# Spare-slot token table: one-hot build moved to Pool, its matmuls given their own PSUM turns, and the ScalarE/VectorE batch order rearranged

A Trainium2 kernel in raw Bass, reviewed for correctness before it was run.

## The reference

~~~python
import numpy as np
import jax
import jax.numpy as jnp
def _softmax(x, axis=-1):
    return jax.nn.softmax(x, axis=axis)
def _gelu(x):
    return jax.nn.gelu(x, approximate=True)
def _silu(x):
    return jax.nn.silu(x)
def _sigmoid(x):
    return jax.nn.sigmoid(x)
def _layernorm(x, axis=-1, eps=1e-05):
    m = jnp.mean(x, axis=axis, keepdims=True)
    v = jnp.var(x, axis=axis, keepdims=True)
    return (x - m) / jnp.sqrt(v + eps)
def _scatter_add(tgt, idx, src, axis=0):
    return tgt.at[idx].add(src)
def _segment_sum(src, seg, n):
    return jax.ops.segment_sum(src, seg, n)
kernel_name = 'mk_xattn_ffn_d1_seqx_r4_78af33'
def setup_inputs(seed: int=0):
    np.random.seed(seed)
    _w = jnp.asarray
    def _rec_inputs():
        import jax
        import jax.numpy as jnp
        _rk = jax.random.key(seed)
        x = 0.5 + 0.2887 * jax.random.normal(jax.random.fold_in(_rk, 1), (4, 512, 512), jnp.float32)
        _lenS = 512 - jax.random.randint(jax.random.fold_in(_rk, 7), (4,), 0, max(1, 512 // 4) + 1, jnp.int32)
        _lenS2 = 512 - jax.random.randint(jax.random.fold_in(_rk, 8), (4,), 0, max(1, 512 // 4) + 1, jnp.int32)
        _ctx_512P = jax.random.normal(jax.random.fold_in(_rk, 11), (4, 16, 128), jnp.float32)
        _ctx_512c = jax.random.dirichlet(jax.random.fold_in(_rk, 511), 0.3 * jnp.ones((16,), jnp.float32), (4, 512))
        _ctx_512t = jnp.einsum('bsk,bkd->bsd', _ctx_512c, _ctx_512P)
        _ctx_512t = _ctx_512t * jax.lax.rsqrt(jnp.mean(jnp.square(_ctx_512t)) + 1e-12) * 0.953939
        ctx_512 = -0.000392918 + 0.999932 * (_ctx_512t + 0.3 * jax.random.normal(jax.random.fold_in(_rk, 611), (4, 512, 128), jnp.float32))
        return (x, ctx_512)
    x, ctx_512 = _rec_inputs()
    def _L0_xattn_setup():
        import jax, jax.numpy as jnp
        import numpy as np
        B, N, D = (16, 512, 128)
        H = 4
        TOP_K_RATIO = 0.3
        key = jax.random.key(seed)
        k1, k2, k3, k4 = jax.random.split(key, 4)
        h = jax.random.normal(k1, (B, N, D), dtype=jnp.float32)
        adj_raw = jax.random.uniform(k2, (B, N, N), dtype=jnp.float32)
        lim = 1.0 / np.sqrt(D)
        Wq = jax.random.uniform(k3, (D, D), minval=-lim, maxval=lim, dtype=jnp.float32)
        Wk = jax.random.uniform(k4, (D, D), minval=-lim, maxval=lim, dtype=jnp.float32)
        gamma_raw = jnp.float32(-0.85)
        return {'h': h, 'adj_raw': adj_raw, 'Wq': Wq, 'Wk': Wk, 'gamma_raw': gamma_raw}
    _L0_xattn_all = _L0_xattn_setup()
    _L0_xattn_in = {k: v for k, v in _L0_xattn_all.items() if k in ('Wq', 'Wk', 'gamma_raw')}
    del _L0_xattn_all
    def _L0_ffn_setup():
        import jax, jax.numpy as jnp
        import numpy as np
        E = 16
        K = 2
        D = 512
        I = 352
        CAP = 256
        VOCAB = 32320
        key = jax.random.key(seed)
        ks = jax.random.split(key, 11)
        B, S = (4, 256)
        sd = 1.0 / np.sqrt(D)
        si = 1.0 / np.sqrt(I)
        return {'x': jax.random.normal(ks[0], (B, S, D), jnp.float32), 'input_ids': jax.random.randint(ks[1], (B, S), 0, VOCAB, dtype=jnp.int64), 'gate_w': jax.random.normal(ks[2], (E, D), jnp.float32) * sd, 'gate_b': jax.random.normal(ks[3], (E,), jnp.float32) * 0.01, 'W1': jax.random.normal(ks[4], (E, I, D), jnp.float32) * sd, 'W3': jax.random.normal(ks[5], (E, I, D), jnp.float32) * sd, 'W2': jax.random.normal(ks[6], (E, D, I), jnp.float32) * si, 'Ws1': jax.random.normal(ks[7], (I, D), jnp.float32) * sd, 'Ws3': jax.random.normal(ks[8], (I, D), jnp.float32) * sd, 'Ws2': jax.random.normal(ks[9], (D, I), jnp.float32) * si}
    _L0_ffn_all = _L0_ffn_setup()
    _L0_ffn_in = {k: v for k, v in _L0_ffn_all.items() if k in ('input_ids', 'gate_w', 'gate_b', 'W1', 'W3', 'W2', 'Ws1', 'Ws3', 'Ws2')}
    del _L0_ffn_all
    return {'x': x, 'ctx_512': ctx_512, 'L0_xattn_Wq': _L0_xattn_in['Wq'], 'L0_xattn_Wk': _L0_xattn_in['Wk'], 'L0_xattn_gamma_raw': _L0_xattn_in['gamma_raw'], 'L0_ffn_input_ids': _L0_ffn_in['input_ids'], 'L0_ffn_gate_w': _L0_ffn_in['gate_w'], 'L0_ffn_gate_b': _L0_ffn_in['gate_b'], 'L0_ffn_W1': _L0_ffn_in['W1'], 'L0_ffn_W3': _L0_ffn_in['W3'], 'L0_ffn_W2': _L0_ffn_in['W2'], 'L0_ffn_Ws1': _L0_ffn_in['Ws1'], 'L0_ffn_Ws3': _L0_ffn_in['Ws3'], 'L0_ffn_Ws2': _L0_ffn_in['Ws2']}
def reference(x, ctx_512, L0_xattn_Wq, L0_xattn_Wk, L0_xattn_gamma_raw, L0_ffn_input_ids, L0_ffn_gate_w, L0_ffn_gate_b, L0_ffn_W1, L0_ffn_W3, L0_ffn_W2, L0_ffn_Ws1, L0_ffn_Ws3, L0_ffn_Ws2):
    import jax
    import jax.numpy as jnp
    def _L0_xattn_ref(h, adj_raw, Wq, Wk, gamma_raw):
        import jax, jax.numpy as jnp
        import numpy as np
        B, N, D = (16, 512, 128)
        H = 4
        TOP_K_RATIO = 0.3
        b, n, dm = h.shape
        d = dm // H
        Q = (h @ Wq.T).reshape(b, n, H, d).transpose(0, 2, 1, 3)
        K = (h @ Wk.T).reshape(b, n, H, d).transpose(0, 2, 1, 3)
        sim = jnp.einsum('bhnd,bhmd->bnm', Q, K) / (jnp.sqrt(jnp.float32(d)) * H)
        k = max(1, int(n * TOP_K_RATIO))
        topk_vals = jax.lax.top_k(sim, k)[0]
        threshold = topk_vals[:, :, -1:]
        sparse_mask = (sim >= threshold).astype(sim.dtype)
        A_learned = jax.nn.sigmoid(sim) * sparse_mask
        A_learned = (A_learned + jnp.swapaxes(A_learned, -1, -2)) * 0.5
        gamma = jax.nn.sigmoid(gamma_raw)
        return (1.0 - gamma) * adj_raw + gamma * A_learned
    def _L0_ffn_ref(x, input_ids, gate_w, gate_b, W1, W3, W2, Ws1, Ws3, Ws2):
        import jax, jax.numpy as jnp
        import numpy as np
        E = 16
        K = 2
        D = 512
        I = 352
        CAP = 256
        VOCAB = 32320
        shape = x.shape
        xt = x.reshape(-1, D)
        T = xt.shape[0]
        logits = xt.astype(jnp.float32) @ gate_w.astype(jnp.float32).T
        scores = jnp.sqrt(jax.nn.softplus(logits))
        _, idx = jax.lax.top_k(scores + gate_b, K)
        w = jnp.take_along_axis(scores, idx, axis=1)
        w = w / jnp.sum(w, axis=1, keepdims=True)
        e = idx.reshape(-1)
        onehot = jax.nn.one_hot(e, E, dtype=jnp.int32)
        pos = jnp.sum(onehot * (jnp.cumsum(onehot, axis=0) - 1), axis=1)
        valid = pos < CAP
        posc = jnp.where(valid, pos, 0)
        x_pairs = jnp.repeat(xt, K, axis=0)
        x_pairs = jnp.where(valid[:, None], x_pairs, 0.0)
        buf = jnp.zeros((E, CAP, D), xt.dtype).at[e, posc].add(x_pairs)
        g = jnp.einsum('ecd,eid->eci', buf, W1).astype(jnp.float32)
        u = jnp.einsum('ecd,eid->eci', buf, W3).astype(jnp.float32)
        h = (jax.nn.silu(g) * u).astype(xt.dtype)
        out = jnp.einsum('eci,edi->ecd', h, W2)
        y_pairs = out[e, posc] * (w.reshape(-1) * valid)[:, None]
        y = y_pairs.reshape(T, K, D).sum(axis=1)
        gs = jax.nn.silu((xt @ Ws1.T).astype(jnp.float32))
        us = (xt @ Ws3.T).astype(jnp.float32)
        shared = (gs * us).astype(xt.dtype) @ Ws2.T
        return (y + shared).astype(x.dtype).reshape(shape)
    x = x + _L0_xattn_ref(ctx_512, _layernorm(x, axis=-1), L0_xattn_Wq, L0_xattn_Wk, L0_xattn_gamma_raw)
    x = x + _L0_ffn_ref(_layernorm(x, axis=-1), L0_ffn_input_ids, L0_ffn_gate_w, L0_ffn_gate_b, L0_ffn_W1, L0_ffn_W3, L0_ffn_W2, L0_ffn_Ws1, L0_ffn_Ws3, L0_ffn_Ws2)
    return x
_drawn_inputs = setup_inputs
def setup_inputs(seed=0):
    import zlib
    import numpy as np
    out = dict(_drawn_inputs(seed))
    spreads = {}
    factors = {}
    for name, (base, spread) in spreads.items():
        noise = np.random.default_rng([zlib.crc32(name.encode()), seed]).standard_normal(out[name].shape)
        drawn = base * np.exp(spread * noise) if base else spread * noise
        out[name] = jnp.asarray(drawn.astype(out[name].dtype))
    for name, factor in factors.items():
        out[name] = (out[name] * factor).astype(out[name].dtype)
    return out
~~~

## The kernel before

This version passed the check below.

Parts that the change does not touch are left out, as marked.

~~~python
from contextlib import ExitStack
import numpy as np
import concourse.bass as bass
from concourse import mybir
ALU = mybir.AluOpType
ACT = mybir.ActivationFunctionType
AX_X = mybir.AxisListType.X
F32 = mybir.dt.float32
F32R = mybir.dt.float32r
BF16 = mybir.dt.bfloat16
I32 = mybir.dt.int32
U32 = mybir.dt.uint32
P = 128
EPS = 1e-5
HEADS = 4
TOP_K_RATIO = 0.3
CAP = 256
SEARCH_STEPS = 5
BIG = 1e30
class Count:
    def __init__(self):
        self.value = 0
# ... lines 23 to 25 left out
def bank_turns(batches):
    order = []
    def attn(b):
        order.extend([("t0", ("q", b)), ("t1", ("k", b))])
        order.extend((f"t{j % 2}", ("sim", b, j)) for j in range(4))
    attn(0)
    attn(1)
    order.extend((f"t{j % 2}", ("adjT", 0, j)) for j in range(4))
    for b in range(batches):
        order.extend((f"t{j % 2}", ("xT", b, j)) for j in range(4))
        if b:
            order.append(("s", ("table", b - 1)))
        order.extend([("s", ("gate", b)), ("s", ("logit", b))])
        if b + 2 < batches:
            attn(b + 2)
        if b + 1 < batches:
            order.extend((f"t{j % 2}", ("adjT", b + 1, j)) for j in range(4))
        order.append(("s", ("place", b)))
    order.append(("s", ("table", batches - 1)))
    seen, turns = {}, {}
    for bank, name in order:
        turns[name] = (bank, seen.get(bank, 0))
        seen[bank] = seen.get(bank, 0) + 1
    return turns, seen
def build(nc, x, ctxT, WqT, WkT, gamma_raw, gateT, gate_b, W1T, W3T, W2T, Ws1T, Ws3T, Ws2T, out):
    B, N, D = x.shape
    DC = ctxT.shape[1]
    E, _, DK, I = W1T.shape
    T = B * N
    NT = N // P
    TILES = T // P
    MI = -(-I // P)
    LAST = I - (MI - 1) * P
    HALVES = CAP // P
    COLS = E * HALVES
    KTH = max(1, int(N * TOP_K_RATIO))
    SHARED = T // CAP
    SIM_SCALE = 1.0 / (float(np.sqrt(np.float32(DC // HEADS))) * HEADS)
    Z_START, Z_LOW, Z_HIGH = 0.52, -0.3, 1.3
    COUNT_LOW, COUNT_HIGH, COUNT_AIM = 0.618 * N, 0.097 * N, KTH - 4.0
    BY_DVE = NT // 2
    SAMPLE = N // 2
# ... lines 68 to 70 left out
    xn_rows = nc.dram_tensor("xn_rows", [T, D], F32).ap()
    turns, fills = bank_turns(B)
    with ExitStack() as ctx:
        def sb(name, shape, dt=F32):
            return ctx.enter_context(nc.sbuf_tensor(name, shape, dt))
        def sem(name):
            return ctx.enter_context(nc.semaphore(name))
        bank = {n: ctx.enter_context(nc.psum_tensor(f"bank_{n}", [P, 512], F32)) for n in ("t0", "t1", "s")}
        gu_bank = [ctx.enter_context(nc.psum_tensor(f"gu_bank{m}", [P, 512], F32)) for m in range(MI)]
        y_bank = [ctx.enter_context(nc.psum_tensor(f"y_bank{a}", [P, D], F32)) for a in range(HALVES)]
# ... lines 81 to 183 left out
        consts_ready = sem("consts_ready")
        pads_ready = sem("pads_ready")
        gamma_ready, gate_hi_ready, gate_split = sem("gamma_ready"), sem("gate_hi_ready"), sem("gate_split")
        filled = {n: sem(f"filled_{n}") for n in bank}
        drained = {n: sem(f"drained_{n}") for n in bank}
        qk_ready = sem("qk_ready")
        sim_ready, tanh_ready = sem("sim_ready"), sem("tanh_ready")
        sim_stats, std_ready = sem("sim_stats"), sem("std_ready")
        sig_ready, adj_ready, adj_added = sem("sig_ready"), sem("adj_ready"), sem("adj_added")
        probe_ready, signs_ready = sem("probe_ready"), sem("signs_ready")
        x_stats = sem("x_stats")
        x1_stats, xn_ready, xn_stored = sem("x1_stats"), sem("xn_ready"), sem("xn_stored")
        soft_ready, score_ready, rough_ready = sem("soft_ready"), sem("score_ready"), sem("rough_ready")
        mask_ready, hot_ready, table_ready = sem("mask_ready"), sem("hot_ready"), sem("table_ready")
        logitT_ready = sem("logitT_ready")
        xT_hi_ready, xT_ready = sem("xT_hi_ready"), sem("xT_ready")
        gu_ready, silu_ready, u_ready = sem("gu_ready"), sem("silu_ready"), sem("u_ready")
        h_ready, h_hi_ready, h_split = sem("h_ready"), sem("h_hi_ready"), sem("h_split")
        y_ready, y_copied, y_added = sem("y_ready"), sem("y_copied"), sem("y_added")
        stored = [sem(f"stored{r}") for r in range(2)]
        gathered = [[sem(f"gathered{r}{a}") for a in range(HALVES)] for r in range(2)]
        scattered = sem("scattered")
        act_step, dve_step, pool_step = sem("act_step"), sem("dve_step"), sem("pool_step")
        block = ctx.enter_context(nc.Block())
        def tile(b, j):
            return NT * (b % 2) + j
        def rows_of(m):
            return P if m < MI - 1 else LAST
        def load_expert(sp, w1, w3, w2, free, count):
            for k, (dst, src, loaded) in enumerate(((w1_raw, w1, w1_loaded), (w3_raw, w3, w3_loaded))):
                if free is not None:
                    sp.wait_ge(free, count + k + 1)
                sp.dma_start(dst[:, :, :], src).then_inc(loaded, 16)
            if free is not None:
                sp.wait_ge(free, count + 3)
            sp.dma_start(w2_raw[:, 0:MI - 1, :],
                         w2[0:(MI - 1) * P, :].rearrange("(c p) d -> p c d", p=P)).then_inc(w2_loaded, 16)
# ... lines 221 to 264 left out
        def _(pe):
            def take(name):
                which, k = turns[name]
                if k:
                    pe.wait_ge(drained[which], k)
                return bank[which], filled[which]
            def attention(b):
                pe.wait_ge(ctx_loaded[b], 16)
                if b == 0:
                    pe.wait_ge(wq_loaded, 16)
                dst, done = take(("q", b))
                nc.tensor.matmul(dst[:, :], wq_sb[:, :], ctx_sb[:, b % 2, :], start=True, stop=True).then_inc(done, 1)
                if b == 0:
                    pe.wait_ge(wk_loaded, 16)
                dst, done = take(("k", b))
                nc.tensor.matmul(dst[:, :], wk_sb[:, :], ctx_sb[:, b % 2, :], start=True, stop=True).then_inc(done, 1)
                pe.wait_ge(qk_ready, 2 * (b + 1))
                for j in range(NT):
                    dst, done = take(("sim", b, j))
                    nc.tensor.matmul(dst[:, :], q_sb[:, j * P:(j + 1) * P], k_sb[:, :],
                                     start=True, stop=True).then_inc(done, 1)
            def turn_adjacency(b):
                pe.wait_ge(adj_ready, NT * (b + 1))
                for i in range(NT):
                    dst, done = take(("adjT", b, i))
                    for j in range(NT):
                        last = nc.tensor.transpose(dst[:, j * P:(j + 1) * P], adj[:, j, i * P:(i + 1) * P], ident[:, :])
                    last.then_inc(done, 1)
            def turn_rows(dst, src):
                for c in range(DK):
                    last = nc.tensor.transpose(dst[:, c * P:(c + 1) * P], src[:, c * P:(c + 1) * P], ident[:, :])
                return last
            def batch_rows(b):
                for j in range(NT):
                    pe.wait_ge(xn_ready, NT * b + j + 1)
                    dst, done = take(("xT", b, j))
                    turn_rows(dst, xn[:, j, :]).then_inc(done, 1)
            def three(dst, w, v, first, last):
                nc.tensor.matmul(dst, w[0], v[0], start=first, stop=False)
                nc.tensor.matmul(dst, w[0], v[1], start=False, stop=False)
                return nc.tensor.matmul(dst, w[1], v[0], start=False, stop=last)
            def gate(b):
                if b == 0:
                    pe.wait_ge(gate_split, 1)
                dst, done = take(("gate", b))
                for r in range(HALVES):
                    pe.wait_ge(xT_ready, NT * b + HALVES * (r + 1))
                    for c in range(DK):
                        last = three(dst[0:E, r * CAP:(r + 1) * CAP], (gate_hi[:, c, :], gate_lo[:, c, :]),
                                     (xT_hi[r][:, c, :], xT_lo[r][:, c, :]), c == 0, c == DK - 1)
                last.then_inc(done, 1)
            def turn_logits(b):
                pe.wait_ge(logitT_ready, b + 1)
                dst, done = take(("logit", b))
                for j in range(NT):
                    last = nc.tensor.transpose(dst[:, j * E:(j + 1) * E], logitT[:, j * P:(j + 1) * P],
                                               ident[0:E, 0:E])
                last.then_inc(done, 1)
            def places(b):
                pe.wait_ge(mask_ready, b + 1)
                dst, done = take(("place", b))
                nc.tensor.matmul(dst[:, 0:NT * E], upper[:, :], mask[:, :, :], start=True, stop=False)
                nc.tensor.matmul(dst[:, 0:NT * E], ones[:, :], before[:, 0:NT, :],
                                 start=False, stop=True).then_inc(done, 1)
            def slot_table(b):
                pe.wait_ge(hot_ready, b + 1)
                dst, done = take(("table", b))
                if b == 0:
                    for a in range(HALVES):
                        for e in range(E):
                            for h in range(HALVES):
                                at = (3 + a) * COLS + HALVES * e + h
                                nc.tensor.matmul(dst[:, at:at + 1], spare_hot[:, a, e, h * P:(h + 1) * P],
                                                 token_id16[:, a:a + 1], start=True, stop=True)
                for k in range(2):
                    for j in range(NT):
                        last = nc.tensor.matmul(dst[:, 0:3 * COLS], row_hot[:, k, j, :], col_hot[:, :, k, j, :],
                                                start=(k == j == 0), stop=(k == 1 and j == NT - 1))
                last.then_inc(done, 1)
            def gate_up(n, r, s, chunks=range(MI)):
                pe.wait_ge(xT_ready, HALVES * n + HALVES)
                for m in chunks:
                    rows = slice(m * P, m * P + rows_of(m))
                    for hi, lo, at in ((w1_hi[s], w1_lo[s], 0), (w3_hi[s], w3_lo[s], CAP)):
                        for c in range(DK):
                            last = three(gu_bank[m][0:rows_of(m), at:at + CAP], (hi[:, c, rows], lo[:, c, rows]),
                                         (xT_hi[r][:, c, :], xT_lo[r][:, c, :]), c == 0, c == DK - 1)
                    last.then_inc(gu_ready, 1)
            def down(n, s):
                for m in range(MI):
                    pe.wait_ge(h_split, MI * n + m + 1)
                    rows = slice(0, rows_of(m))
                    for a in range(HALVES):
                        if m == 0:
                            if not isinstance(n, int) or n > 0:
                                pe.wait_ge(y_copied, HALVES * n - HALVES + a + 1)
                        tokens = slice(a * P, a * P + P)
                        last = three(y_bank[a][:, :], (hidden_hi[rows, m, tokens], hidden_lo[rows, m, tokens]),
                                     (w2_hi[s][rows, m, :], w2_lo[s][rows, m, :]), m == 0, m == MI - 1)
                        if m == MI - 1:
                            last.then_inc(y_ready, 1)
            def expert_rows(n, r, count):
                for a in range(HALVES):
                    pe.wait_ge(gathered[r][a], 16 * count)
                    pe.wait_ge(drained[f"t{a}"], fills[f"t{a}"] + (n - SHARED))
                    turn_rows(bank[f"t{a}"], x_slots[r][:, a, :]).then_inc(filled[f"t{a}"], 1)
            def expert(i, r, more):
                n = SHARED + 2 * i + r
                e = 2 * i + r
                pe.wait_ge(w_split, 3 * e + 2)
                gate_up(n, r, r)
                if more:
                    expert_rows(n + 1, 1 - r, i + 1 + r)
                pe.wait_ge(w_split, 3 * e + 3)
                down(n, r)
            pe.wait_ge(consts_ready, 1)
            attention(0)
            attention(1)
            turn_adjacency(0)
            for b in range(B):
# ... lines 385 to 388 left out
                if b == 0:
                    pe.wait_ge(shared_split, 2)
                gate_up(2 * b, 0, 1, range(1))
                turn_logits(b)
                gate_up(2 * b, 0, 1, range(1, MI))
                if b == 0:
                    pe.wait_ge(shared_split, 3)
                down(2 * b, 1)
                if b + 2 < B:
                    attention(b + 2)
                if b + 1 < B:
                    turn_adjacency(b + 1)
                    gate_up(2 * b + 1, 1, 1)
                    places(b)
                    down(2 * b + 1, 1)
            gate_up(SHARED - 1, 1, 1, range(1))
            places(B - 1)
            gate_up(SHARED - 1, 1, 1, range(1, MI))
            slot_table(B - 1)
            down(SHARED - 1, 1)
            expert_rows(SHARED, 0, 1)
            with pe.Fori(0, E // 2 - 1) as i:
                expert(i, 0, True)
                expert(i, 1, True)
            expert(E // 2 - 1, 0, True)
            expert(E // 2 - 1, 1, False)
        @block.scalar
        def _(act):
            steps = Count()
            def chained(ins):
                ins.then_inc(act_step, 1)
                act.wait_ge(act_step, steps.up())
            def given(name):
                which, k = turns[name]
                act.wait_ge(filled[which], k + 1)
                return bank[which], drained[which]
            def attention(b):
                for name, dst, scale in (("q", q_sb, SIM_SCALE), ("k", k_sb, 1.0)):
                    src, free = given((name, b))
                    nc.scalar.activation(dst[:, :], src[:, :], ACT.Copy, scale=scale).then_inc(qk_ready, 1)
                    free_after(free)
                for j in range(NT):
                    if b >= 2:
                        act.wait_ge(adj_ready, NT * (b - 1))
                    src, free = given(("sim", b, j))
                    nc.scalar.activation(sim[b % 2][:, j, :], src[:, :], ACT.Copy).then_inc(sim_ready, 1)
                    free_after(free)
            def tanhs(b):
# ... lines 437 to 439 left out
                nc.scalar.activation(adj[:, :, :], sim[b % 2][:, :, :], ACT.Tanh, scale=0.5).then_inc(tanh_ready, 1)
            def free_after(free):
                act.drain().then_inc(free, 1)
            def silu(n, m):
                rows = rows_of(m)
# ... lines 445 to 453 left out
            def hidden_high(n, m):
                act.wait_ge(h_ready, MI * n + m + 1)
                rows = rows_of(m)
                nc.scalar.activation(hidden_hi[0:rows, m, :], hidden[0:rows, m, :], ACT.Copy).then_inc(h_hi_ready, 1)
            def weight_high(k, s, count, ready):
                raw, hi, _ = weight_parts(s)[k]
                act.wait_ge((w1_loaded, w3_loaded, w2_loaded)[k], (32 if k == 2 else 16) * count)
                nc.scalar.activation(hi[:, :, :], raw[:, :, :], ACT.Copy).then_inc(ready, 1)
            def result(n):
# ... lines 463 to 467 left out
            def row_sums(b, k):
# ... lines 469 to 476 left out
                if k == 1:
                    act.sem_inc(x_stats, 1)
            def count(b, k):
                act.wait_ge(probe_ready, SEARCH_STEPS * b + k + 1)
                for j in range(BY_DVE, NT):
# ... lines 482 to 499 left out
            attention(0)
            count(0, 0)
            tanhs(0)
            count(0, 1)
            act.wait_ge(pads_ready, 1)
            row_sums(0, 0)
            count(0, 2)
            row_sums(0, 1)
            count(0, 3)
            weight_high(0, 1, 1, shared_hi_ready)
            count(0, 4)
            attention(1)
            weight_high(1, 1, 1, shared_hi_ready)
            weight_high(2, 1, 1, shared_hi_ready)
            for b in range(B):
                more = b + 1 < B
                if more:
                    count(b + 1, 0)
                else:
                    for k in range(3):
                        weight_high(k, 0, 2, w_hi_ready)
                batch_rows_high(b, (0, 1))
                if more:
                    count(b + 1, 1)
                batch_rows_high(b, (2, 3))
                if more:
                    count(b + 1, 2)
                    row_sums(b + 1, 0)
                src, free = given(("gate", b))
                chained(nc.scalar.activation(logitT[:, :], src[0:E, :], ACT.Copy))
                act.sem_inc(free, 1)
                act.sem_inc(logitT_ready, 1)
                if more:
                    count(b + 1, 3)
                hidden_values(2 * b, 0)
                src, free = given(("logit", b))
                if b:
                    act.wait_ge(mask_ready, b)
                chained(nc.scalar.activation(logit[:, :, :], src[:, 0:NT * E].rearrange("p (j e) -> p j e", j=NT),
                                             ACT.Copy))
                act.sem_inc(free, 1)
                if more:
                    count(b + 1, 4)
                hidden_values(2 * b, 1)
# ... lines 544 to 552 left out
                    attention(b + 2)
                chained(nc.scalar.activation(soft[:, :, :], logit[:, :, :], ACT.Abs))
                chained(nc.scalar.activation(soft[:, :, :], soft[:, :, :], ACT.Exp, scale=-1.0))
                nc.scalar.activation(soft[:, :, :], soft[:, :, :], ACT.Ln, bias=1.0).then_inc(soft_ready, 1)
                act.wait_ge(score_ready, b + 1)
                chained(nc.scalar.activation(rough[:, :, :], score[:, :, :], ACT.Ln))
                nc.scalar.activation(rough[:, :, :], rough[:, :, :], ACT.Exp, scale=0.5).then_inc(rough_ready, 1)
                result(2 * b)
                for m in range(MI):
                    hidden_values(2 * b + 1, m)
                    if m:
                        hidden_high(2 * b + 1, m - 1)
                hidden_high(2 * b + 1, MI - 1)
                result(2 * b + 1)
            def rows_high(n, r):
                for a in range(HALVES):
                    act.wait_ge(filled[f"t{a}"], fills[f"t{a}"] + (n - SHARED) + 1)
                    nc.scalar.activation(xT_hi[r][:, :, a * P:(a + 1) * P],
                                         bank[f"t{a}"][:, :].rearrange("p (c t) -> p c t", c=DK),
                                         ACT.Copy).then_inc(xT_hi_ready, 1)
            def expert(i, r, more=True):
                n = SHARED + 2 * i + r
                e = 2 * i + r
                if more:
                    weight_high(0, 1 - r, e + 3, w_hi_ready)
                act.wait_ge(gu_ready, MI * n + 1)
                silu(n, 0)
# ... lines 580 to 597 left out
                for a in range(HALVES):
                    act.wait_ge(y_ready, HALVES * n + a + 1)
                    nc.scalar.activation(y_sb[r][:, a, :], y_bank[a][:, :], ACT.Copy,
                                         scale=table[:, 1, bass.ds(HALVES * (2 * i + r) + a, 1)]).then_inc(y_copied, 1)
            rows_high(SHARED, 0)
            expert(0, 0)
# ... lines 604 to 610 left out
        def _(dve):
# ... lines 612 to 617 left out
            def chained(ins):
                after(mark(ins))
            def given(name):
                which, k = turns[name]
                dve.wait_ge(filled[which], k + 1)
                return bank[which], drained[which]
            def stats(rows, mv, done):
                for j in range(NT):
                    last = nc.vector.bn_stats(bn[:, j, :], rows(j))
# ... lines 627 to 788 left out
            def place_tokens(b):
# ... lines 790 to 808 left out
                tokens = token_id[:, NT * b:NT * b + NT]
                nc.vector.tensor_tensor(col_hot[:, 0], col_hot[:, 2],
                                        tokens.unsqueeze(1).unsqueeze(3).to_broadcast(each), ALU.mult)
                last = nc.vector.tensor_tensor(col_hot[:, 1], col_hot[:, 2],
                                               weight[:, :, :].unsqueeze(3).to_broadcast(each), ALU.mult)
                if b == 0:
                    for a in range(HALVES):
                        chained(nc.vector.tensor_scalar(spare[:, a, :], place[:, a, :], token_id[:, a:a + 1],
                                                        float(CAP - 1), ALU.subtract, ALU.add))
                        chained(nc.vector.scalar_tensor_tensor(out=spare[:, a, :], in0=mask[:, a, :],
                                                               scalar=float(2 * CAP), in1=spare[:, a, :],
                                                               op0=ALU.mult, op1=ALU.add))
                        for e in range(E):
                            last = nc.vector.tensor_scalar(spare_hot[:, a, e, :], iota_slot[:, :],
                                                           spare[:, a, e:e + 1], None, ALU.is_equal)
                chained(last)
                dve.sem_inc(hot_ready, 1)
            def add_table(b):
                src, free = given(("table", b))
                got = src[:, 0:3 * COLS].rearrange("p (v c) -> p v c", v=3)
                if b == 0:
                    nc.vector.tensor_copy(table[:, :, :], got)
                    chained(nc.vector.tensor_copy(spare_tab[:, :], src[:, 3 * COLS:4 * COLS]))
                    chained(nc.vector.tensor_tensor(spare_tab[:, :], spare_tab[:, :], src[:, 4 * COLS:5 * COLS], ALU.add))
                else:
                    chained(nc.vector.tensor_tensor(table[:, :, :], table[:, :, :], got, ALU.add))
                dve.sem_inc(free, 1)
            def rows_low(which, count, dst, free):
                dve.wait_ge(xT_hi_ready, count)
                hi, lo = dst
                nc.vector.tensor_tensor(lo, which[:, :].rearrange("p (c t) -> p c t", c=DK), hi.bitcast(F32),
                                        ALU.subtract).then_inc(xT_ready, 1)
                dve.drain().then_inc(free, 1)
            def batch_rows_low(b, tiles):
                for j in tiles:
                    src, free = given(("xT", b, j))
                    at = slice((j % 2) * P, (j % 2 + 1) * P)
                    rows_low(src, NT * b + j + 1, (xT_hi[j // 2][:, :, at], xT_lo[j // 2][:, :, at]), free)
            def weight_low(k, s, count):
                raw, hi, lo = weight_parts(s)[k]
                dve.wait_ge(w_hi_ready, count)
                nc.vector.tensor_tensor(lo[:, :, :], raw[:, :, :], hi[:, :, :].bitcast(F32),
                                        ALU.subtract).then_inc(w_split, 1)
# ... lines 852 to 857 left out
            for b in range(B):
                more = b + 1 < B
                threshold(b)
                adjacency(b)
                if more:
                    prepare(b + 1)
                if b:
                    choose(b - 1)
                residual(b)
                if more:
                    start(b + 1)
                    search(b + 1, 0)
                else:
                    for k in range(3):
                        weight_low(k, 0, k + 1)
                if b:
                    place_tokens(b - 1)
                batch_rows_low(b, (0, 1))
                if more:
                    search(b + 1, 1)
                if b:
                    add_table(b - 1)
                batch_rows_low(b, (2, 3))
                if more:
                    search(b + 1, 2)
                    search(b + 1, 3)
                    search(b + 1, 4)
            choose(B - 1)
            place_tokens(B - 1)
            add_table(B - 1)
            chained(nc.vector.tensor_scalar(table[:, 2, :], table[:, 2, :], -1.0, 1.0, ALU.mult, ALU.add))
            chained(nc.vector.tensor_tensor(spare_tab[:, :], spare_tab[:, :], table[:, 2, :], ALU.mult))
            nc.vector.tensor_tensor(slot_token[:, :], spare_tab[:, :], table[:, 0, :], ALU.add).then_inc(table_ready, 1)
            def slot_rows_low(n, r):
                for a in range(HALVES):
                    at = slice(a * P, (a + 1) * P)
                    rows_low(bank[f"t{a}"], HALVES * n + a + 1, (xT_hi[r][:, :, at], xT_lo[r][:, :, at]),
                             drained[f"t{a}"])
            def product(n, m):
                rows = rows_of(m)
# ... lines 898 to 900 left out
            def hidden_low(n, m):
                rows = rows_of(m)
                dve.wait_ge(h_hi_ready, MI * n + m + 1)
                nc.vector.tensor_tensor(hidden_lo[0:rows, m, :], hidden[0:rows, m, :],
                                        hidden_hi[0:rows, m, :].bitcast(F32), ALU.subtract).then_inc(h_split, 1)
            def expert(i, r, more):
                n = SHARED + 2 * i + r
                e = 2 * i + r
# ... lines 909 to 929 left out
        def _(pool):
            steps = Count()
            def chained(ins):
                ins.then_inc(pool_step, 1)
                pool.wait_ge(pool_step, steps.up())
            chained(nc.gpsimd.memset(ones[:, :], 1.0))
            chained(nc.gpsimd.affine_select(out=ident[:, :], in_=ones[:, :], compare_op=ALU.is_equal, fill=0.0,
# ... lines 937 to 952 left out
            def shared_low():
                for k, (raw, hi, lo) in enumerate(weight_parts(1)):
                    pool.wait_ge(shared_hi_ready, k + 1)
                    nc.gpsimd.tensor_tensor(lo[:, :, :], raw[:, :, :], hi[:, :, :].bitcast(F32),
                                            ALU.subtract).then_inc(shared_split, 1)
            def spread(b):
                pool.wait_ge(sim_stats, b + 1)
                nc.gpsimd.tensor_tensor(std_s[:, :], mv_s[:, :, 1], half_power[:, 0:NT], ALU.pow).then_inc(std_ready, 1)
            def sigmoids(b):
                if b == 0:
                    pool.wait_ge(gamma_ready, 1)
                pool.wait_ge(tanh_ready, b + 1)
                nc.gpsimd.tensor_scalar(adj[:, :, :], adj[:, :, :], 1.0, gamma_c[:, 3:4],
                                        ALU.add, ALU.mult).then_inc(sig_ready, 1)
# ... lines 967 to 969 left out
            def base(b):
                pool.wait_ge(x_stats, b + 1)
                chained(nc.gpsimd.tensor_scalar(x_var[:, :], x_moment[:, 1, :], 1.0 / D, 0.0, ALU.mult, ALU.add))
                rstd(x_var[:, :])
# ... lines 974 to 981 left out
            def add_adjacency(b):
                for j in range(NT):
                    t = tile(b, j)
                    pool.wait_ge(adj_ready, NT * b + j + 1)
                    nc.gpsimd.tensor_tensor(x_sb[:, t, :], x_sb[:, t, :], adj[:, j, :],
                                            ALU.add).then_inc(adj_added, 1)
            def normed(b):
                pool.wait_ge(x1_stats, b + 1)
                if b:
                    pool.wait_ge(xn_stored, 16 * b)
                rstd(mv_y[:, :, 1])
                chained(nc.gpsimd.tensor_tensor(ln_add[:, :], mv_y[:, :, 0], ln_a[:, :], ALU.mult))
                chained(nc.gpsimd.tensor_scalar(ln_add[:, :], ln_add[:, :], -1.0, 0.0, ALU.mult, ALU.add))
                for j in range(NT):
                    nc.gpsimd.tensor_scalar(xn[:, j, :], x_sb[:, tile(b, j), :], ln_a[:, j:j + 1],
                                            ln_add[:, j:j + 1], ALU.mult, ALU.add).then_inc(xn_ready, 1)
                pool.wait_ge(xn_ready, NT * (b + 1))
            def scores(b):
                pool.wait_ge(soft_ready, b + 1)
                if b:
                    pool.wait_ge(mask_ready, b)
                chained(nc.gpsimd.tensor_scalar(score[:, :, :], logit[:, :, :], 0.0, 1e-30, ALU.max, ALU.add))
                chained(nc.gpsimd.tensor_tensor(score[:, :, :], score[:, :, :], soft[:, :, :], ALU.add))
                pool.sem_inc(score_ready, 1)
            def hidden_values(n):
                def low(m):
                    rows = rows_of(m)
                    pool.wait_ge(h_hi_ready, MI * n + m + 1)
                    nc.gpsimd.tensor_tensor(hidden_lo[0:rows, m, :], hidden[0:rows, m, :],
                                            hidden_hi[0:rows, m, :].bitcast(F32), ALU.subtract).then_inc(h_split, 1)
                for m in range(MI):
                    rows = rows_of(m)
                    pool.wait_ge(u_ready, MI * n + m + 1)
                    pool.wait_ge(silu_ready, MI * n + m + 1)
                    nc.gpsimd.tensor_tensor(hidden[0:rows, m, :], silu_g[0:rows, m, :], up_u[0:rows, m, :],
                                            ALU.mult).then_inc(h_ready, 1)
                    if m:
                        low(m - 1)
                low(MI - 1)
            def add_residual(n):
                b, half = n // 2, n % 2
                for a in range(HALVES):
                    pool.wait_ge(y_copied, HALVES * n + a + 1)
                    nc.gpsimd.tensor_tensor(y_sb[half][:, a, :], y_sb[half][:, a, :],
                                            x_sb[:, tile(b, HALVES * half + a), :], ALU.add).then_inc(y_added, 1)
            def gather(e):
                r = e % 2
                for a in range(HALVES):
                    if e >= 2:
                        pool.wait_ge(filled[f"t{a}"], fills[f"t{a}"] + e - 1)
                    at = HALVES * e + a
                    nc.gpsimd.indirect_dma_start(
                        out=x_slots[r][:, a, :], out_offset=None, in_=xn_rows[:, :],
                        in_offset=bass.IndirectOffsetOnAxis(ap=slot_token[:, at:at + 1], axis=0),
                    ).then_inc(gathered[r][a], 16)
            def scatter(e):
                for a in range(HALVES):
                    at = HALVES * e + a
                    pool.wait_ge(y_copied, HALVES * (SHARED + e) + a + 1)
                    if at:
                        pool.wait_ge(scattered, 16 * at)
                    nc.gpsimd.indirect_dma_start(
                        out=out_rows[:, :], out_offset=bass.IndirectOffsetOnAxis(ap=slot_token[:, at:at + 1], axis=0),
                        in_=y_sb[e % 2][:, a, :], in_offset=None, compute_op=ALU.add,
                    ).then_inc(scattered, 16)
            pool.wait_ge(gate_hi_ready, 1)
            nc.gpsimd.tensor_tensor(gate_lo[:, :, :], gate_sb[:, :, :], gate_hi[:, :, :].bitcast(F32),
                                    ALU.subtract).then_inc(gate_split, 1)
# ... lines 1050 to 1056 left out
            for b in range(B):
# ... lines 1058 to 1063 left out
                add_residual(2 * b)
                if more:
                    add_adjacency(b + 1)
                if b + 2 < B:
                    spread(b + 2)
                hidden_values(2 * b + 1)
                if more:
                    normed(b + 1)
                else:
                    pool.wait_ge(table_ready, 1)
                    pool.wait_ge(xn_stored, 16 * B)
                    gather(0)
                    gather(1)
                add_residual(2 * b + 1)
            for r in range(2):
                pool.wait_ge(stored[r], 16 * (SHARED // 2))
            for e in range(E):
                if e + 2 < E:
                    gather(e + 2)
                scatter(e)
_OUT = (4, 512, 512)
def kernel(x, ctx_512, L0_xattn_Wq, L0_xattn_Wk, L0_xattn_gamma_raw, L0_ffn_input_ids, L0_ffn_gate_w, L0_ffn_gate_b,
           L0_ffn_W1, L0_ffn_W3, L0_ffn_W2, L0_ffn_Ws1, L0_ffn_Ws3, L0_ffn_Ws2):
    import concourse.bacc as _bacc
    from concourse.bass_utils import run_bass_kernel_spmd as _run
    def by_rows(w):
        w = np.swapaxes(np.asarray(w), -1, -2)
# ... lines 1091 to 1109 left out
    for name, a in laid.items():
        a = np.ascontiguousarray(a)
        arrays[f"in_{name}"] = a
        args.append(nc.dram_tensor(f"in_{name}", a.shape, mybir.dt.from_np(a.dtype), kind="ExternalInput").ap())
    args.append(nc.dram_tensor("out_0", _OUT, F32, kind="ExternalOutput").ap())
# ... lines 1115 to 1118 left out
~~~

## The change

The change takes the spare-slot work out of batch 0's critical path. VectorE now computes only the spare slot numbers, Pool expands them into `spare_hot`, and TensorE multiplies them by the token ids in two separate turns of bank `s`, which VectorE folds into `spare_tab` during batches 2 and 3. The first search count of batches 2 and 3 moves earlier on ScalarE, into the second FFN half of batches 0 and 1. The first expert's weight split moves behind the last batch's row split.

~~~diff
--- before.py
+++ after.py
@@ -40,8 +40,10 @@
             attn(b + 2)
         if b + 1 < batches:
             order.extend((f"t{j % 2}", ("adjT", b + 1, j)) for j in range(4))
         order.append(("s", ("place", b)))
+        if 1 <= b <= 2:
+            order.append(("s", ("spare", b - 1)))
     order.append(("s", ("table", batches - 1)))
     seen, turns = {}, {}
     for bank, name in order:
         turns[name] = (bank, seen.get(bank, 0))
@@ -194,8 +196,9 @@
         x_stats = sem("x_stats")
         x1_stats, xn_ready, xn_stored = sem("x1_stats"), sem("xn_ready"), sem("xn_stored")
         soft_ready, score_ready, rough_ready = sem("soft_ready"), sem("score_ready"), sem("rough_ready")
         mask_ready, hot_ready, table_ready = sem("mask_ready"), sem("hot_ready"), sem("table_ready")
+        spare_ready, spare_hot_ready = sem("spare_ready"), sem("spare_hot_ready")
         logitT_ready = sem("logitT_ready")
         xT_hi_ready, xT_ready = sem("xT_hi_ready"), sem("xT_ready")
         gu_ready, silu_ready, u_ready = sem("gu_ready"), sem("silu_ready"), sem("u_ready")
         h_ready, h_hi_ready, h_split = sem("h_ready"), sem("h_hi_ready"), sem("h_split")
@@ -325,18 +328,20 @@
                 dst, done = take(("place", b))
                 nc.tensor.matmul(dst[:, 0:NT * E], upper[:, :], mask[:, :, :], start=True, stop=False)
                 nc.tensor.matmul(dst[:, 0:NT * E], ones[:, :], before[:, 0:NT, :],
                                  start=False, stop=True).then_inc(done, 1)
+            def spare_tokens(a):
+                pe.wait_ge(spare_hot_ready, a + 1)
+                dst, done = take(("spare", a))
+                for e in range(E):
+                    for h in range(HALVES):
+                        at = HALVES * e + h
+                        last = nc.tensor.matmul(dst[:, at:at + 1], spare_hot[:, a, e, h * P:(h + 1) * P],
+                                                token_id16[:, a:a + 1], start=True, stop=True)
+                last.then_inc(done, 1)
             def slot_table(b):
                 pe.wait_ge(hot_ready, b + 1)
                 dst, done = take(("table", b))
-                if b == 0:
-                    for a in range(HALVES):
-                        for e in range(E):
-                            for h in range(HALVES):
-                                at = (3 + a) * COLS + HALVES * e + h
-                                nc.tensor.matmul(dst[:, at:at + 1], spare_hot[:, a, e, h * P:(h + 1) * P],
-                                                 token_id16[:, a:a + 1], start=True, stop=True)
                 for k in range(2):
                     for j in range(NT):
                         last = nc.tensor.matmul(dst[:, 0:3 * COLS], row_hot[:, k, j, :], col_hot[:, :, k, j, :],
                                                 start=(k == j == 0), stop=(k == 1 and j == NT - 1))
@@ -400,8 +405,10 @@
                     turn_adjacency(b + 1)
                     gate_up(2 * b + 1, 1, 1)
                     places(b)
                     down(2 * b + 1, 1)
+                    if b:
+                        spare_tokens(b - 1)
             gate_up(SHARED - 1, 1, 1, range(1))
             places(B - 1)
             gate_up(SHARED - 1, 1, 1, range(1, MI))
             slot_table(B - 1)
@@ -510,22 +517,21 @@
             count(0, 4)
             attention(1)
             weight_high(1, 1, 1, shared_hi_ready)
             weight_high(2, 1, 1, shared_hi_ready)
+            count(1, 0)
             for b in range(B):
                 more = b + 1 < B
-                if more:
-                    count(b + 1, 0)
+                batch_rows_high(b, (0, 1))
+                if more:
+                    count(b + 1, 1)
+                batch_rows_high(b, (2, 3))
+                if more:
+                    count(b + 1, 2)
+                    row_sums(b + 1, 0)
                 else:
                     for k in range(3):
                         weight_high(k, 0, 2, w_hi_ready)
-                batch_rows_high(b, (0, 1))
-                if more:
-                    count(b + 1, 1)
-                batch_rows_high(b, (2, 3))
-                if more:
-                    count(b + 1, 2)
-                    row_sums(b + 1, 0)
                 src, free = given(("gate", b))
                 chained(nc.scalar.activation(logitT[:, :], src[0:E, :], ACT.Copy))
                 act.sem_inc(free, 1)
                 act.sem_inc(logitT_ready, 1)
@@ -561,8 +567,10 @@
                 for m in range(MI):
                     hidden_values(2 * b + 1, m)
                     if m:
                         hidden_high(2 * b + 1, m - 1)
+                    if m == 1 and b + 2 < B:
+                        count(b + 2, 0)
                 hidden_high(2 * b + 1, MI - 1)
                 result(2 * b + 1)
             def rows_high(n, r):
                 for a in range(HALVES):
@@ -817,20 +825,23 @@
                                                         float(CAP - 1), ALU.subtract, ALU.add))
                         chained(nc.vector.scalar_tensor_tensor(out=spare[:, a, :], in0=mask[:, a, :],
                                                                scalar=float(2 * CAP), in1=spare[:, a, :],
                                                                op0=ALU.mult, op1=ALU.add))
-                        for e in range(E):
-                            last = nc.vector.tensor_scalar(spare_hot[:, a, e, :], iota_slot[:, :],
-                                                           spare[:, a, e:e + 1], None, ALU.is_equal)
+                    dve.sem_inc(spare_ready, 1)
                 chained(last)
                 dve.sem_inc(hot_ready, 1)
+            def add_spare(a):
+                src, free = given(("spare", a))
+                if a == 0:
+                    chained(nc.vector.tensor_copy(spare_tab[:, :], src[:, 0:COLS]))
+                else:
+                    chained(nc.vector.tensor_tensor(spare_tab[:, :], spare_tab[:, :], src[:, 0:COLS], ALU.add))
+                dve.sem_inc(free, 1)
             def add_table(b):
                 src, free = given(("table", b))
                 got = src[:, 0:3 * COLS].rearrange("p (v c) -> p v c", v=3)
                 if b == 0:
-                    nc.vector.tensor_copy(table[:, :, :], got)
-                    chained(nc.vector.tensor_copy(spare_tab[:, :], src[:, 3 * COLS:4 * COLS]))
-                    chained(nc.vector.tensor_tensor(spare_tab[:, :], spare_tab[:, :], src[:, 4 * COLS:5 * COLS], ALU.add))
+                    chained(nc.vector.tensor_copy(table[:, :, :], got))
                 else:
                     chained(nc.vector.tensor_tensor(table[:, :, :], table[:, :, :], got, ALU.add))
                 dve.sem_inc(free, 1)
             def rows_low(which, count, dst, free):
@@ -866,13 +877,12 @@
                 residual(b)
                 if more:
                     start(b + 1)
                     search(b + 1, 0)
-                else:
-                    for k in range(3):
-                        weight_low(k, 0, k + 1)
                 if b:
                     place_tokens(b - 1)
+                if b > 1:
+                    add_spare(b - 2)
                 batch_rows_low(b, (0, 1))
                 if more:
                     search(b + 1, 1)
                 if b:
@@ -881,8 +891,11 @@
                 if more:
                     search(b + 1, 2)
                     search(b + 1, 3)
                     search(b + 1, 4)
+                else:
+                    for k in range(3):
+                        weight_low(k, 0, k + 1)
             choose(B - 1)
             place_tokens(B - 1)
             add_table(B - 1)
             chained(nc.vector.tensor_scalar(table[:, 2, :], table[:, 2, :], -1.0, 1.0, ALU.mult, ALU.add))
@@ -1023,8 +1036,14 @@
                 for a in range(HALVES):
                     pool.wait_ge(y_copied, HALVES * n + a + 1)
                     nc.gpsimd.tensor_tensor(y_sb[half][:, a, :], y_sb[half][:, a, :],
                                             x_sb[:, tile(b, HALVES * half + a), :], ALU.add).then_inc(y_added, 1)
+            def spare_slots(a):
+                pool.wait_ge(spare_ready, 1)
+                for e in range(E):
+                    last = nc.gpsimd.tensor_scalar(spare_hot[:, a, e, :], iota_slot[:, :],
+                                                   spare[:, a, e:e + 1], 1.0, ALU.is_equal, ALU.mult)
+                last.then_inc(spare_hot_ready, 1)
             def gather(e):
                 r = e % 2
                 for a in range(HALVES):
                     if e >= 2:
@@ -1074,8 +1093,10 @@
                     pool.wait_ge(xn_stored, 16 * B)
                     gather(0)
                     gather(1)
                 add_residual(2 * b + 1)
+                if b < HALVES:
+                    spare_slots(b)
             for r in range(2):
                 pool.wait_ge(stored[r], 16 * (SHARED // 2))
             for e in range(E):
                 if e + 2 < E:
~~~

## The check

The check is the build for the chip, then a run in the instruction-level simulator with its race detector on. The run must end, and the outputs must be finite and agree with the reference within bounds. The ways it can end:

A. it passes
B. a data race: two accesses to the same memory (SBUF, PSUM or DRAM) that nothing orders, a PSUM bank conflict among them
C. a semaphore race: a wait that different increments can meet, or an increment or clear that is not ordered with a wait and can change what the wait sees
D. deadlock or hang: instructions wait on each other for ever, whether the build finds the cycle, the simulator stops, or the run times out
E. NaN or inf turns up in an output or on the way
F. wrong values: finite, but they differ from the reference by more than the check allows
G. a read of memory that was never written or still holds another tile's data, or an access out of bounds
H. the build refuses the kernel: no space, an operand or instruction that the hardware rules do not allow, or a check of the builder such as low-precision accumulation
I. the chip stops the program with an error

## The review, before the run

**Turns of bank `s`.** The new list gives gate0, logit0, place0 | table0, gate1, logit1, place1, spare0 | table1, gate2, logit2, place2, spare1 | table2, gate3, logit3, place3 | table3. The visible PE calls follow that order: `spare_tokens(b - 1)` comes after `places(b)` for b=1,2. VectorE drains place1, spare0, table1 and then place2, spare1, table2, as its calls `place_tokens`, `add_spare`, `add_table` run. Safe.

**Deadlock, PE.** At the end of PE trip 1, spare0 waits for place1 to be drained, which happens in VectorE trip 2 after `search(3, 0)`. That search needs ScalarE's `count(3, 0)`, now in ScalarE trip 1 at m==1. `turn_adjacency(2)`, `attention(3)` and `gate_up(3, ...)` are already issued by then. No cycle.

**Deadlock, ScalarE.** `count(b + 2, 0)` waits for `start(b+2)` in VectorE trip b+1. This needs `add_adjacency(b+1)` and `spread(b+2)`, both ahead of Pool's `hidden_values(2b+1)`, and `rough_ready`, which ScalarE has already signalled. No cycle. Counts (1,0), (2,0) and (3,0) each occur once.

**Deadlock, Pool.** `spare_slots(0)` ends Pool trip 0 and waits for `place_tokens(0)` in VectorE trip 1. The Pool work that needs is already issued. Safe.

**Weight split.** `weight_high` and `weight_low` move together behind the last row split, with the same counts 1 to 3. Safe.

**`spare_hot` and `spare_tab`.** Pool writes each half of `spare_hot` once, and PE waits for `spare_hot_ready` a+1. `spare_tab` is copied at a=0 and added to at a=1, both chained. The Pool compare followed by multiply by 1.0 keeps the 0/1 values. Safe.

**Least trust: the tail of `place_tokens(0)`.** The old loop over `e` did more than build `spare_hot`. It rebound `last` to the newest VectorE instruction before `chained(last)`. With the loop gone, `last` for b==0 is still `nc.vector.tensor_tensor(col_hot[:, 1], ...)`, issued before the four chained `spare` operations.

`chained` is `after(mark(ins))`. Going by its Pool and ScalarE twins, it attaches `dve_step += 1` to the given instruction and waits for the next number of a Python counter. The late `chained(last)` therefore puts an increment on an instruction that runs earlier than those already numbered.

Let the counter stand at S. In machine order:
- `col_hot[:, 1]` completes: S+1.
- The first `spare[:, 0]` operation (A0) increments to S+2, but the wait behind it asks for S+1.
- The `scalar_tensor_tensor` on `spare[:, 0]` (B0) increments to S+3, and its wait asks for S+2.
- A1 increments to S+4 and waits for S+3. B1 increments to S+5 and waits for S+4.
- `dve.sem_inc(spare_ready, 1)` follows. Only then comes the wait for S+5.

Each of the four waits behind A0, B0, A1 and B1 is one short. The wait after A0 is met by `col_hot[:, 1]` alone, so B0 reads `in1=spare[:, a, :]` while nothing shows that A0's write has landed. A1 and B1 repeat this.

`spare_ready` also fires with B1 possibly in flight, so by itself it does not order Pool's `spare[:, a, e:e + 1]` for a=1 behind its writer.

The Trainium skill page "VectorE: DVE Perf Modes" says the drain between VectorE operations does not make a same-engine read-after-write safe. The `chained` wait was the only protection. For b>0 `last` is still the newest instruction, and after S+5 the counter agrees again, so only this stretch is exposed.

The increments come from one in-order engine, so their order is not ambiguous. The visible fault is the unordered access to `spare`, rather than a semaphore race or a hang.

Chances: A 4%, B 81%, C 7%, D 2%, E 1%, F 2%, G 1%, H 2%, I 0%.

Forecast: B

## The result

The version failed with a data race.

~~~text
RaceCondition: Single-core race (core 0)
READ(spare) without proper synchronization with prior op WRITE(spare) which is DVE instruction #305, but this READ is only synchronized with DVE instructions through #304.
Prior Instruction I-3469 : DVE TensorScalarPtr out=[dt.float32@spare_set:[[32, 128], [1, 16]]] in=[dt.float32@place_set:[[64, 128], [1, 16]], dt.float32@token_id_set:[[16, 128], [1, 1]], 255] op0=AluOpType.subtract reverse0=False op1=AluOpType.add reverse1=False apply_transpose=False is_tensor_scalar_addr=False is_scalar_tensor_tensor=False is_tensor_tensor_scan=False negate_second_output=False  update:S[dve_step]++1
Current Instruction I-3471 : DVE TensorScalarPtr wait:S[dve_step]>=194 out=[dt.float32@spare_set:[[32, 128], [1, 16]]] in=[dt.float32@mask_set:[[64, 128], [1, 16]], 512, dt.float32@spare_set:[[32, 128], [1, 16]]] op0=AluOpType.mult reverse0=False op1=AluOpType.add reverse1=False apply_transpose=False is_tensor_scalar_addr=False is_scalar_tensor_tensor=True is_tensor_tensor_scan=False negate_second_output=False  update:S[dve_step]++1
~~~

## The repair

A later version passed the same check. Against the failing version:

~~~diff
--- before.py
+++ after.py
@@ -813,28 +813,28 @@
                 each = [P, 2, NT, COLS]
                 last = nc.vector.tensor_tensor(col_hot[:, 2], iota_row[:, 0:COLS].unsqueeze(1).unsqueeze(1).to_broadcast(each),
                                                column[:, :, :].unsqueeze(3).to_broadcast(each), ALU.is_equal)
                 chained(last)
                 tokens = token_id[:, NT * b:NT * b + NT]
                 nc.vector.tensor_tensor(col_hot[:, 0], col_hot[:, 2],
                                         tokens.unsqueeze(1).unsqueeze(3).to_broadcast(each), ALU.mult)
                 last = nc.vector.tensor_tensor(col_hot[:, 1], col_hot[:, 2],
                                                weight[:, :, :].unsqueeze(3).to_broadcast(each), ALU.mult)
+                chained(last)
+                dve.sem_inc(hot_ready, 1)
                 if b == 0:
                     for a in range(HALVES):
                         chained(nc.vector.tensor_scalar(spare[:, a, :], place[:, a, :], token_id[:, a:a + 1],
                                                         float(CAP - 1), ALU.subtract, ALU.add))
                         chained(nc.vector.scalar_tensor_tensor(out=spare[:, a, :], in0=mask[:, a, :],
                                                                scalar=float(2 * CAP), in1=spare[:, a, :],
                                                                op0=ALU.mult, op1=ALU.add))
                     dve.sem_inc(spare_ready, 1)
-                chained(last)
-                dve.sem_inc(hot_ready, 1)
             def add_spare(a):
                 src, free = given(("spare", a))
                 if a == 0:
                     chained(nc.vector.tensor_copy(spare_tab[:, :], src[:, 0:COLS]))
                 else:
                     chained(nc.vector.tensor_tensor(spare_tab[:, :], spare_tab[:, :], src[:, 0:COLS], ALU.add))
                 dve.sem_inc(free, 1)
             def add_table(b):
                 src, free = given(("table", b))
~~~

## Which parts matter

Each of these was run through the same check:

- only the part of the repair at lines 822 to 822 (from `if b == 0:`) of the failing version: was refused by the build ("AssertionError: I-3468: 2 semaphore updates (dve_step, dve_step) on one instruction; bass accepts 1. The compiler would reject dve_step. Put dve_step on a later instruction. /   line 884, in _: place_tokens(b - 1) /   line 832, in place_tokens: chained(last)")
- only the part of the repair at lines 830 to 831 (from `chained(last)`) of the failing version: deadlocked ("DeadlockException: Deadlock detected! / simulate(): machine quiescent with 7 timeline(s) still parked — deadlock: /   core 0 I-2175: parked on SemWait { wait: SyncWait { sync_type: semaphore, id: 125, ant_name: Some("filled_s"), wait_mode: sem_ge_imm, wait_value: Some(5), wait_reg: None }, receive_overhead_ns: 8 }")

## Why

The fault is in `place_tokens(0)`. The change removed the loop over `e` whose last `nc.vector.tensor_scalar(spare_hot[:, a, e, :], ...)` rebound `last`. It kept `chained(last)` below the block. For `b == 0`, `last` now still names the `col_hot[:, 1]` instruction, which is issued before the four `spare` operations.

`chained` is `after(mark(ins))`, and both bodies are left out. Pool's and ScalarE's versions put one increment on the given instruction and wait for the next value of a build-time counter. The runs fit the same reading on VectorE. The late call therefore gives an early instruction an increment, while the build counter numbers that increment last.

The printed numbers agree. I-3469 is the `subtract`/`add` write of `spare`, DVE #305. I-3471 is the `scalar_tensor_tensor` that reads it, and it waits for `dve_step>=194`. The refused build places I-3468 directly before it, as the instruction that received two `dve_step` updates through `chained(last)`. So I-3468 is `col_hot[:, 1]`, and I-3469 is the a=0 `tensor_scalar`.

With the counter at 193:
- I-3468 completes and raises `dve_step` to 194.
- I-3469 completes and raises it to 195, but the wait behind it was numbered 194.
- I-3471 may start once I-3468 is done. It is synchronised "only ... through #304" and reads `spare`, which #305 may still be writing.

By the same arithmetic the other `spare` waits are one short as well. `dve.sem_inc(spare_ready, 1)` then stands behind a wait that does not cover the last `scalar_tensor_tensor`. The detector stopped at the first pair, so no run shows this.

The repair moves `chained(last)` and `dve.sem_inc(hot_ready, 1)` above `if b == 0:`. I-3468 then takes 194 and is waited for at 194. The first `spare` write takes 195 and is waited for at 195, and so on. Each wait again names the instruction in front of it. This is a cure, because the read is held until the write completes.

The part runs show that the insertion and the deletion belong together:
- Insertion alone marks I-3468 twice, and the build refuses it.
- Deletion alone leaves `hot_ready` without any increment. PE's `slot_table(0)` waits for `hot_ready` at 1. In the turns of bank `s`, table0 is the fourth fill and gate1 the fifth. PE is therefore stopped at table0, and ScalarE's `given(("gate", 1))` waits for `filled_s` to reach 5, the wait printed. The PE calls themselves are in omitted lines; their place follows from `bank_turns`.

The deletion run reported no race on `spare`. VectorE issues the `spare` operations before `batch_rows_low(1, (0, 1))`, whose drains PE needs to fill xT(1, 2) and xT(1, 3). ScalarE comes to gate1 after `batch_rows_high(1, (2, 3))`, whose body is left out. The run therefore most likely passed the `spare` operations cleanly, which points at the late `chained(last)` as the whole cause.

The earlier place of `hot_ready` is not what removes the race. Moving only `chained(last)` and leaving the `hot_ready` line where it was should also serve (not run). The new PSUM turns, `spare_slots`, the moved `count` calls and the moved weight split are untouched by the repair, and the repaired version passed with them.

## On a chip

Harm is likely, though no chip run is shown: the Trainium skill's page "VectorE: DVE Perf Modes" reports that a VectorE operation reading what the previous one just wrote, with no semaphore between them, saw stale data on trn2, in cases close to this one but not the same. By the code, stale `spare` values would give wrong spare slots, and through `spare_tab` wrong or repeated rows in `slot_token`, which the gathers and the accumulating scatters use.

## The review in hindsight

The review was right in letter and cause. The deciding step was to ask what `last` names once the loop is gone: "With the loop gone, `last` for b==0 is still `nc.vector.tensor_tensor(col_hot[:, 1], ...)`". It then counted `dve_step` in machine order rather than in build order.

Its prediction that the wait after the first `spare` operation "asks for S+1" and is met by `col_hot[:, 1]` alone matches the tool, with S at 193 and the printed wait at 194. The pair it named, the `tensor_scalar` write and the `scalar_tensor_tensor` read, is the pair reported.

It also separated this from a semaphore race by noting that one in-order engine makes all the increments. Its further claim about `spare_ready` follows from the same count but was not reached by the run. The parts it called safe are left alone by the repair, and that version passed.

## What to carry to other kernels

When a helper numbers its waits from a build-time counter, each call must mark an instruction that is issued after all those already marked on that engine. An increment put on an older instruction makes every wait numbered in between one short. When a change deletes or moves a loop that rebinds a variable such as `last`, look up which instruction the variable names at each later use. Moving such a call means inserting and deleting together: here the insertion alone was refused by the build, and the deletion alone, which also took out the only `hot_ready` increment, deadlocked.
